# A change to a kernel

A Trainium2 kernel in raw Bass. Each change is traced through the code before it is run; then its result is given, and at the end why.

## The inputs

From the reference program:

~~~python
kernel_name = 'mk_early_fusion_embed_d4_tok_img768_r4_b00562'
~~~

The reference program's inputs, by name, type and shape:

~~~text
x: float32 [16, 3, 84, 84]
x_txt: int32 [16, 77]
L0_tok_conv_w: float32 [192, 3, 16, 16]
L0_tok_conv_b: float32 [192]
L0_tok_pos_table: float32 [1024, 192]
L0_txt_token_embeddings: float32 [50257, 192]
L0_attn_position_embeds: float32 [511, 192]
L0_attn_Wq: float32 [4, 48, 192]
L0_attn_Wk: float32 [4, 48, 192]
L0_attn_bk: float32 [768]
L0_attn_Wv: float32 [4, 48, 48]
L0_attn_bv: float32 [192]
L0_attn_r_kernel: float32 [192, 12, 64]
L0_attn_r_w_bias: float32 [12, 64]
L0_attn_r_r_bias: float32 [12, 64]
L0_attn_Wo: float32 [192, 192]
L0_attn_bo: float32 [192]
L0_attn_gamma: float32 [192]
L0_attn_beta: float32 [192]
L0_ffn_slots: float32 [64, 192]
L0_ffn_scale: float32 [64]
L0_ffn_fc1_weight: float32 [64, 192, 768]
L0_ffn_fc1_bias: float32 [64, 768]
L0_ffn_fc2_weight: float32 [64, 768, 192]
L0_ffn_fc2_bias: float32 [64, 192]
L0_ffn_norm_weight: float32 [192]
L1_attn_ln1_g: float32 [192]
L1_attn_ln1_b: float32 [192]
L1_attn_in_proj_w: float32 [192, 768]
L1_attn_conv_w: float32 [384, 4]
L1_attn_conv_b: float32 [384]
L1_attn_out_proj_w: float32 [384, 192]
L1_attn_ln2_g: float32 [192]
L1_attn_ln2_b: float32 [192]
L1_attn_qkv_w: float32 [192, 576]
L1_attn_qkv_b: float32 [576]
L1_attn_attn_proj_w: float32 [192, 192]
L1_attn_attn_proj_b: float32 [192]
L1_attn_ln3_g: float32 [192]
L1_attn_ln3_b: float32 [192]
L1_attn_ffn1_w: float32 [192, 768]
L1_attn_ffn1_b: float32 [768]
L1_attn_ffn2_w: float32 [768, 192]
L1_attn_ffn2_b: float32 [192]
L1_ffn_router_w: float32 [8, 192]
L1_ffn_w1: float32 [8, 512, 192]
L1_ffn_w2: float32 [8, 192, 512]
L2_attn_w_q: float32 [192, 768]
L2_attn_w_k: float32 [192, 768]
L2_attn_w_v: float32 [192, 768]
L2_attn_w_o: float32 [768, 192]
L2_attn_b_o: float32 [192]
L2_ffn_in_weight: float32 [768, 192]
L2_ffn_in_bias: float32 [768]
L2_ffn_out_weight: float32 [768, 192]
L3_attn_W_qkv: float32 [192, 576]
L3_attn_b_qkv: float32 [576]
L3_ffn_router_w: float32 [8, 192]
L3_ffn_w1: float32 [8, 192, 768]
L3_ffn_b1: float32 [8, 768]
L3_ffn_w2: float32 [8, 768, 192]
L3_ffn_b2: float32 [8, 192]
~~~

## The kernel

This version passes the check below. Parts that the changes do not touch are left out, as marked.

~~~python
from contextlib import ExitStack, contextmanager
import numpy as np
import concourse.bass as bass
from concourse import mybir
F32 = mybir.dt.float32
I32 = mybir.dt.int32
ACT = mybir.ActivationFunctionType
ALU = mybir.AluOpType
AX = mybir.AxisListType
NB = 16
T = 102
NPATCH = 25
# ... lines 13 to 52 left out
SBANKS, TBANKS, OBANKS, XBANKS, FBANKS = (0, 1), (2, 3), (4, 5), (6, 7), (2, 3, 6, 7)
# ... lines 54 to 92 left out
def build(nc, t, out, scratch, flat, notes):
# ... lines 94 to 96 left out
    with ctx:
        def sb(name, shape, dt=F32):
            return ctx.enter_context(nc.sbuf_tensor(name, shape, dt))
# ... lines 100 to 177 left out
        XS = [V[:].rearrange("p (b d) -> p b d", b=NB), SLOTS[0:T, 0:NB * D].rearrange("p (b d) -> p b d", b=NB)]
# ... lines 179 to 187 left out
        ident = sb("ident", [128, 128])
# ... lines 189 to 248 left out
        POS = [a0(T, HEADS, T) for _ in range(2)]
# ... lines 250 to 280 left out
        psum = [ctx.enter_context(nc.psum_tensor(f"bank{k}", [128, 512], F32)) for k in range(8)]
# ... lines 282 to 289 left out
        signal("patches_loaded", "ids_loaded", "words_loaded", "words_behind", "w0_loaded", "w1_loaded", "w2_loaded",
# ... lines 291 to 305 left out
               "bias_loaded", *(f"{w}_{x}{j}" for w in ("fc1", "fc2") for x in ("loaded", "used") for j in range(QRING)),
# ... lines 307 to 321 left out
        PROJBANK = OBANKS[1]
        SCORES, VALUES = (SBANKS + XBANKS[:1], SBANKS), (OBANKS[:1] + XBANKS[1:], OBANKS[:1])
# ... lines 324 to 339 left out
        def _(sp):
# ... lines 341 to 366 left out
            with at.loop(sp, NG) as g:
# ... lines 368 to 384 left out
                for _ in range(2):
# ... lines 386 to 470 left out
        def _(pool):
# ... lines 472 to 478 left out
            step(pool.memset(ident[:], 0.0))
            step(pool.affine_select(out=ident[:], in_=ident[:], compare_op=ALU.not_equal, fill=1.0, base=0,
# ... lines 481 to 500 left out
            def powers(n):
                for _ in range(n):
# ... lines 503 to 544 left out
            pool.tensor_copy(PICK.rearrange("p (s c) -> p s c", s=NSLOT), ident[0:NSLOT, 0:NSLOT].unsqueeze(2).to_broadcast([NSLOT, NSLOT, 32])
# ... lines 546 to 634 left out
        def _(dve):
# ... lines 636 to 642 left out
            def full(k):
                dve.wait_ge(sem[f"bank_full{k}"], at.take(f"bank_full{k}"))
                return psum[k]
# ... lines 646 to 654 left out
            def passed(banks, n=1):
                for _ in range(n):
# ... lines 657 to 699 left out
            def minima(n, pos):
                k = SCORES[pos][n % len(SCORES[pos])]
                dve.wait_ge(sem["scores_ready"], at.take("scores_ready"))
                scores = psum[k][0:T, 0:TU].rearrange("p (h t) -> p h t", h=HPU)
# ... lines 704 to 721 left out
            def attention(dv, pos, finish, between=None):
                for s in range(STEPS + 1):
                    n = s - 6
                    if 0 <= n < UNITS and av_filled(dv, n % UPB):
                        tile, k = 3 * av_place(dv, HPU * (n % UPB))[3], VALUES[pos][fill_of(dv, n) % len(VALUES[pos])]
                        dve.wait_ge(sem["values_ready"], at.take("values_ready"))
                        src = psum[k][:, 0:3 * T].rearrange("p (k t) -> p k t", k=3)
# ... lines 729 to 739 left out
            def values(v, dv, bias):
                per = 2 * D // dv
                v5 = by_head(dv)
                for first in range(0, GB * HEADS, per):
                    k = at.bank(OBANKS)
# ... lines 745 to 753 left out
            def pairs(consume):
                for first in range(0, GB, 2):
                    k = at.bank(OBANKS)
# ... lines 757 to 761 left out
            for k in SBANKS + OBANKS:
# ... lines 763 to 779 left out
            for g in range(NG):
                k = at.bank(OBANKS)
# ... lines 782 to 904 left out
            def slot_scores(g):
                k = at.bank(OBANKS)
# ... lines 907 to 910 left out
            def slot_minima(g):
                k = at.bank(SBANKS)
                dve.wait_ge(sem["scores_ready"], at.take("scores_ready"))
                o = psum[k][0:NSLOT, 0:TG].rearrange("p (b t) -> p b t", b=GB)
# ... lines 915 to 933 left out
            def hidden_columns():
                for half in range(2):
                    k = at.bank(SBANKS)
                    src = full(k)[:, 0:3 * 128].rearrange("p (f c) -> p f c", f=3)
                    free(dve.tensor_copy(HS[:, 3 * half:3 * half + 3, :], src), k)
            def slot_outputs():
                k = at.bank(OBANKS)
                free(dve.tensor_copy(YR, full(k)[:, 0:D]), k)
            def output_columns(q):
                k = at.bank(OBANKS)
# ... lines 944 to 955 left out
            for first in range(0, NB, 2):
                k = at.bank(OBANKS)
# ... lines 958 to 969 left out
            def convolve(g):
                for c in range(CT3):
                    dve.wait_ge(sem["gated"], at.take("gated"))
                    k = at.bank(SBANKS)
# ... lines 974 to 1019 left out
            def logits(g):
                k = at.bank(OBANKS)
# ... lines 1022 to 1054 left out
            def places(between=None):
# ... lines 1056 to 1058 left out
                k = at.bank(OBANKS)
# ... lines 1060 to 1086 left out
                k = at.bank(OBANKS)
                free(dve.tensor_copy(TABLE, full(k)[0:HALVES, 0:TILE // 2]), k)
                k = at.bank(OBANKS)
# ... lines 1090 to 1097 left out
            def experts(biases=None):
# ... lines 1099 to 1101 left out
                def turned_rows(i):
                    k = at.bank(SBANKS)
                    free(dve.tensor_copy(XTG[i % 2], full(k)[:, 0:2 * TILE]), k)
                def outputs(i):
                    k = at.bank(OBANKS)
# ... lines 1107 to 1138 left out
            k = at.bank(OBANKS)
# ... lines 1140 to 1162 left out
            def attend_3(g):
                for first in range(0, GB, 2):
                    k = at.bank(OBANKS)
# ... lines 1166 to 1170 left out
                k = at.bank(SBANKS)
# ... lines 1172 to 1193 left out
        def _(act):
# ... lines 1195 to 1198 left out
            def full(k):
                act.wait_ge(sem[f"bank_full{k}"], at.take(f"bank_full{k}"))
                return psum[k]
# ... lines 1202 to 1206 left out
            def mark(name):
                n = at.bank(MARKS)
                give(activation(amarked[:, n:n + 1], ident[0:1, 0:1], ACT.Copy), name)
            def turned(dst, scale=None, bias=None):
# ... lines 1211 to 1223 left out
            def expert_hidden(n, func, bias=None):
                give(activation(amarked[:, 0:1], ident[0:1, 0:1], func), "gelu_loaded")
# ... lines 1226 to 1246 left out
            def attention(pos=None):
                for s in range(UNITS + 4):
# ... lines 1249 to 1252 left out
                    if s < UNITS:
                        k = SCORES[bool(pos)][s % len(SCORES[bool(pos)])]
                        act.wait_ge(sem["probs_in"], at.take("probs_in"))
                        for j in range(HPU):
                            p = PB[s % 4][:, j, :]
                            last = activation(p, p if pos else psum[k][0:T, cols(j)], ACT.Exp, scale=-1.0,
# ... lines 1259 to 1273 left out
            with at.loop(act, NG) as g:
                turned(XT)
# ... lines 1276 to 1315 left out
            turned(XT)
            for g in range(NG):
                slot_exponentials(CW[g % 2], lambda bb: LG4[g % 2][:, bb, :], g % 2, T)
                if g + 1 < NG:
                    turned(XT)
                k = at.bank(SBANKS)
                slot_exponentials(DP[g % 2], lambda bb: psum[k][0:NSLOT, cols(bb)], 2 + g % 2, NSLOT)
# ... lines 1323 to 1349 left out
            with at.loop(act, NG) as g:
                turned(XT, g1[:, 0, :], b1[:, 0, :])
# ... lines 1352 to 1357 left out
            with at.loop(act, NG) as g:
                turned(XT, g1[:, 1, :], b1[:, 1, :])
# ... lines 1360 to 1372 left out
            with at.loop(act, NG) as g:
                turned(XT, g1[:, 2, :], b1[:, 2, :])
                hidden(FT, ACT.Gelu, lambda m: bf1[:, m:m + 1])
            def router_inputs():
                for g in range(NG):
                    turned(XT)
# ... lines 1379 to 1383 left out
            with at.loop(act, NG) as g:
                turned(XT)
# ... lines 1386 to 1394 left out
            with at.loop(act, NG) as g:
                turned(XT)
                hidden(FT, ACT.Gelu, lambda m: bi2[:, m:m + 1])
            with at.loop(act, NG) as g:
                turned(XT)
# ... lines 1400 to 1407 left out
        def _(pe):
            at = Count("pe", notes)
            def claim(banks, k=None):
                k = at.bank(banks) if k is None else k
                pe.wait_ge(sem[f"bank_free{k}"], at.now(f"bank_full{k}") + 1)
                return k, psum[k]
            def filled(ins, k):
                ins.then_inc(sem[f"bank_full{k}"], at.one(f"bank_full{k}"))
                return k, at.now(f"bank_full{k}")
            def moved(*fillings):
                for k, n in fillings:
                    pe.wait_ge(sem[f"bank_free{k}"], n + 1)
# ... lines 1420 to 1430 left out
            def turn_group(src, part_of):
                out = []
                for part in range(2):
                    k, p = claim(XBANKS)
                    for bb in range(GB):
                        last = pe.transpose(p[0:KD, cols(bb)], part_of(src, bb, part), ident[0:T, 0:T])
                    out.append(filled(last, k))
# ... lines 1438 to 1442 left out
            def xt(x=XN, part_of=halves):
                pe.wait_ge(sem["xn_ready"], at.take("xn_ready"))
                moved(*turn_group(x, part_of))
# ... lines 1446 to 1450 left out
            def pairs(pieces):
                out = []
                for first in range(0, GB, 2):
                    k, p = claim(OBANKS)
                    for bb in (first, first + 1):
                        last = product(p[0:T, (bb - first) * D:(bb - first + 1) * D], pieces(bb))
                    out.append(filled(last, k))
                return out
            def mlp(tiles, w1, x, w2):
                tokens = []
                for m in range(tiles):
                    k, p = claim(FBANKS)
                    last = product(p[:, 0:TG], [(w1[:, part, m * 128:(m + 1) * 128], x(part)) for part in range(2)])
                    tokens.append(filled(last, k))
                for first in range(0, GB, 2):
                    k, p = claim(OBANKS)
                    for bb in (first, first + 1):
                        for m in range(tiles):
                            if bb == 0:
                                moved(tokens[m])
                            last = pe.matmul(p[0:T, (bb - first) * D:(bb - first + 1) * D], HT[:, m, cols(bb)],
                                             w2[:, m, 0:D], start=m == 0, stop=m == tiles - 1)
                    filled(last, k)
            def attention(per_tile, dv, wo, v_moved, pos=None):
# ... lines 1475 to 1480 left out
                for s in range(STEPS):
                    if s < UNITS:
# ... lines 1483 to 1488 left out
                        for j in range(HPU):
                            tile = unit // per_tile * HPU + j
                            last = pe.matmul(psum[k][0:T, cols(j)], QT[:, tile, cols(bb)],
# ... lines 1492 to 1494 left out
                    for bb in range(GB):
                        for i in range(3):
# ... lines 1497 to 1501 left out
                            for m in range(i * parts // 3, (i + 1) * parts // 3):
                                last = pe.matmul(psum[PROJBANK][0:T, 0:D], OT[bb % 2][:, m, :], wo[:, m, :],
                                                 start=m == 0, stop=m == parts - 1)
                            if i == 2:
                                filled(last, PROJBANK)
                    n = s - 5
                    if 0 <= n < UNITS:
# ... lines 1509 to 1511 left out
                        if n == 0:
                            moved(*v_moved)
                        moved(pt_moved[n])
                        if f >= len(places) and (unit == 0 or av_filled(dv, unit - 1)):
                            taken(f - len(places))
                        for j in range(HPU):
                            h = HPU * unit + j
                            row, rows, tile, _ = av_place(dv, h)
                            last = pe.matmul(psum[k][row:row + rows, cols(tile)],
                                             by_head(dv)[:, bb * HEADS + h, :], PT[n % 2][:, j, :],
                                             start=True, stop=True)
                        if av_filled(dv, unit):
                            last.then_inc(sem["values_ready"], 1)
                    n = s - 3
                    if 0 <= n < UNITS:
                        pe.wait_ge(sem["probs_ready"], at.take("probs_ready"))
                        k, p = claim(TBANKS)
                        for j in range(HPU):
                            last = pe.transpose(p[0:T, cols(j)], PB[n % 4][:, j, :], ident[0:T, 0:T])
                        pt_moved[n] = filled(last, k)
                    if pos and s in POS_STEPS:
                        pos(2 + POS_STEPS.index(s) // 3, 2 * (POS_STEPS.index(s) % 3), 2)
                at.one("values_taken", fills(dv) * GB)
                at.one("exp_ready", len(banks))
            pe.wait_ge(sem["patches_loaded"], 64)
            for g in range(NG):
                k, p = claim(OBANKS)
                for n in range(KP // 128):
                    for j in range(GB):
                        last = pe.matmul(p[32 * j:32 * j + NPATCH, 0:D], patchT[:, n, g * GB + j, :], convT[:, n, :],
                                         start=n == 0, stop=n == KP // 128 - 1)
                f = filled(last, k)
            moved(f)
            pe.wait_ge(sem["constants_ready"], 1)
            pe.wait_ge(sem["xn_ready"], at.take("xn_ready"))
            k, p = claim(XBANKS)
            for part in range(2):
                last = pe.transpose(p[0:KD, part * NSLOT:(part + 1) * NSLOT], SL2[:, part * KD:(part + 1) * KD],
                                    ident[0:NSLOT, 0:NSLOT])
            filled(last, k)
            fresh.append(True)
            pe.wait_ge(sem["w0_loaded"], W0_LOADS)
            r_moved = []
            for p6 in range(6):
                k, p = claim(TBANKS)
                r_moved.append(filled(product(p[:, 0:NREL], [(rker[:, part, p6 * 128:(p6 + 1) * 128],
                                                              posT[:, part, :]) for part in range(2)]), k))
            moved(*r_moved[-2:])
            pe.wait_ge(sem["halves_cleared"], at.take("halves_cleared", 2))
            with at.loop(pe, NG) as g:
                xt()
                def project(w, p6):
                    k, p = claim(FBANKS)
                    part, c = p6 // 3, (p6 % 3) * 128
                    return filled(pe.matmul(p[:, 0:TG], w[:, part, c:c + 128], XT[:, part, :],
                                            start=True, stop=True), k)
                def pos(bb, first=0, n=len(POS_PAIRS), banks=XBANKS):
                    for pair in POS_PAIRS[first:first + n]:
                        k, p = claim(banks)
                        for j, h in enumerate(pair):
                            last = pe.matmul(p[0:T, j * NREL:(j + 1) * NREL], head(QR, h, 2, 64, cols(bb)),
                                             head(RT, h, 2, 64, slice(0, NREL)), start=True, stop=True)
                            if j == 0:
                                say_taken(last)
                        filled(last, k)
                q_moved = [project(wq0, p6) for p6 in range(4)]
                moved(*q_moved[0:2])
                pos(0, 0, 2, FBANKS)
                q_moved += [project(wq0, p6) for p6 in (4, 5)]
                moved(*q_moved[2:4])
                pos(0, 2, 2, FBANKS)
                moved(*q_moved[4:6])
                pos(0, 4, 2, FBANKS)
                pos(1, 0, 6, FBANKS)
                k_moved = [project(wk0, p6) for p6 in range(6)]
                v_moved = []
                for first in range(0, GB, 2):
                    k, p = claim(OBANKS)
                    for bb in (first, first + 1):
                        for part in range(2):
                            c = (bb - first) * D + part * KD
                            last = pe.matmul(p[0:T, c:c + KD], XT[:, part, cols(bb)], wv0[:, part, :],
                                             start=True, stop=True)
                    v_moved.append(filled(last, k))
                moved(*k_moved[-2:])
                attention(2, 16, wo0, v_moved, pos)
            def slot_logits(g):
                xt(XND[g])
                k, p = claim(OBANKS)
                for bb in range(GB):
                    last = product(p[0:T, bb * NSLOT:(bb + 1) * NSLOT], token_rows(XT, bb, slT, 0, NSLOT))
# ... lines 1603 to 1608 stand in the diff
                moved(logits)
                k = at.bank(SBANKS)
                pe.wait_ge(sem[f"bank_free{k}"], at.now(f"bank_full{k}") + 1)
# ... lines 1612 to 1631 stand in the diff
                    pe.matmul(p[:, c:c + NSLOT], x[:, bb, 0:128], DW[g % 2][:, bb, :], start=True, stop=True)
                for bb in range(GB):
                    c = GB * NSLOT + bb * NSLOT // 2
                    for odd in range(2):
# ... lines 1636 to 1641 stand in the diff
            def into_slots(q):
                j = q % QRING
                pe.wait_ge(sem[f"fc1_loaded{j}"], 48 * (q // QRING + 1))
                for c0, c1 in ((0, 512), (512, FF)):
                    k, p = claim(TBANKS)
                    o = p[:, 0:c1 - c0]
                    for r in range(RING):
                        s = RING * q + r
                        pe.matmul(o[32 * r:32 * r + 32], YTF[:, NB * s:NB * s + 32],
                                  FULL[j][:, r, c0:c1], start=True, stop=False)
                    for r in range(RING):
                        s, rows = RING * q + r, slice(64 * (r % 2), 64 * (r % 2) + 64)
                        pe.matmul(o[32 * r:32 * r + 32], YTH[rows, NB * (s // 2):NB * (s // 2) + 32],
                                  HALF[j][rows, r // 2, c0:c1], start=False, stop=False)
                    filled(pe.matmul(o, PICK[:, 128 * q:128 * q + 128], BIAS[:, c0:c1], start=False, stop=True), k)
            def out_of_slots(q):
                j = q % QRING
                pe.wait_ge(sem[f"fc2_loaded{j}"], (64 if j == 2 else 16) * (q // QRING + 1))
                moved(*hidden_in[q])
                k, p = claim(OBANKS)
                for f in range(FT):
                    for r in range(RING):
                        last = pe.matmul(p[32 * r:32 * r + 32, 0:D], HS[:, f, 32 * r:32 * r + 32],
                                         SECOND[j][r][:, f * D:(f + 1) * D], start=f == 0, stop=f == FT - 1)
                        if q + 1 < QUADS and f == 0 and r == 0:
                            last.then_inc(sem[f"fc1_used{(q + 1) % QRING}"], 1)
                slot_out[q] = filled(last, k)
            def turn_hidden(q):
                hidden_moved = [(k, at.now(f"bank_full{k}")) for k in TBANKS]
                moved(*hidden_moved)
                hidden_in[q] = []
                for part in range(2):
                    k, p = claim(SBANKS)
                    for f in range(3):
                        last = pe.transpose(p[:, f * 128:(f + 1) * 128],
                                            HR[:, (3 * part + f) * 128:(3 * part + f + 1) * 128], ident[:])
                        if part == 0 and f == 0 and q > 0:
                            last.then_inc(sem[f"fc2_used{(q - 1) % QRING}"], 1)
                        if part == 0 and f == 1 and q == 0:
                            last.then_inc(sem["fc1_used0"], 1)
                    hidden_in[q].append(filled(last, k))
            def turn_outputs(q):
                moved(slot_out[q])
                k, p = claim(OBANKS)
                for part in range(2):
                    last = pe.transpose(p[0:KD, part * 128:(part + 1) * 128], YR[:, part * KD:(part + 1) * KD],
                                        ident[:])
                    if part == 0 and q == QUADS - 1:
                        last.then_inc(sem[f"fc2_used{q % QRING}"], 1)
                return filled(last, k)
            hidden_in, slot_out = {}, {}
            pe.wait_ge(sem["yt_padded"], 3)
            pe.wait_ge(sem["bias_loaded"], 16)
            for q in range(QUADS + 1):
                if q < QUADS:
                    into_slots(q)
                if q > 0:
                    out_of_slots(q - 1)
                if q < QUADS:
                    turn_hidden(q)
                if q > 0:
                    y_moved = turn_outputs(q - 1)
            pe.wait_ge(sem[f"bank_free{y_moved[0]}"], at.now(f"bank_full{y_moved[0]}") + 1)
            y2 = {}
            for s in range(NB + 1):
                if s < NB:
                    k, p = claim(XBANKS)
                    for part in range(2):
                        last = pe.transpose(p[0:NSLOT, part * KD:(part + 1) * KD], Y2T[:, part, :, s],
                                            ident[0:KD, 0:KD])
                    y2[s] = filled(last, k)
                if s >= 1:
                    b = s - 1
                    moved(y2[b])
                    if b % 2 == 0:
                        k, p = claim(OBANKS)
                        kk = k
                    last = pe.matmul(psum[kk][0:T, (b % 2) * D:(b % 2 + 1) * D], CT[:, b, :], Y2[b % 2],
                                     start=True, stop=True)
                    if b % 2:
                        filled(last, kk)
            pe.wait_ge(sem["w1_loaded"], 16 * W1_LOADS)
            pe.wait_ge(sem["padded"], 1)
            def zeros_there(n):
                pe.wait_ge(sem["halves_cleared"], at.take("halves_cleared", n))
            def convolution_in():
                at.first_banks()
                xt()
                for c in range(CT3):
                    k, p = claim(SBANKS)
                    filled(product(p[:, 0:TG], two(win1, c * 128, (c + 1) * 128)), k)
                    k, p = claim(TBANKS)
                    filled(product(p[:, 0:TG], two(win1, INNER + c * 128, INNER + (c + 1) * 128)), k)
# ... lines 1735 to 1740 stand in the diff
                    convolution_in()
                    convolution_out(place)
            convolution_in()
            convolution_out(0)
            convolution_out(1)
            zeros_there(1)
            with at.loop(pe, NG) as g:
                xt()
                qk = []
                for dst in range(6):
                    k, p = claim(XBANKS)
                    qk.append(filled(product(p[:, 0:TG], two(wqk1, dst * 128, (dst + 1) * 128)), k))
                v_moved = pairs(lambda bb: token_rows(XT, bb, wqkv1, 2 * D, 3 * D))
                moved(*qk[-2:])
                attention(4, 16, wp1, v_moved)
            with at.loop(pe, NG) as g:
                xt()
                mlp(FT, wf1, lambda part: XT[:, part, :], wf2)
            def stay_busy(n):
                for _ in range(n):
                    pe.matmul(psum[SBANKS[0]][:, 0:128], ident[:], ident[:], start=True, stop=True)
            def router_inputs(w, layer):
                for g in range(NG):
                    pe.wait_ge(sem["xn_ready"], at.take("xn_ready"))
                    turned = turn_group(XS[layer][:, g * GB:(g + 1) * GB, :], in_twos)
                    stay_busy(3)
                    moved(*turned)
                    fresh.append(True)
                    k, p = claim(OBANKS)
                    for bb in range(GB):
                        last = product(p[0:T, bb * NE:(bb + 1) * NE], token_rows(XT, bb, w, 0, NE))
                    filled(last, k)
                    stay_busy(5)
            def ranks():
                stay_busy(18)
                pe.wait_ge(sem["mask_ready"], at.take("mask_ready"))
                k, p = claim(OBANKS)
                pe.matmul(p[0:T, 0:NE], ones[0:T, 0:T], COUNT, start=True, stop=True)
                filled(pe.matmul(p[0:T, NE:2 * NE], BEFORE, COUNT, start=True, stop=True), k)
                stay_busy(24)
            def tables():
                k, p = claim(OBANKS)
                for j in range(PICKS):
                    if j % 8 == 0:
                        pe.wait_ge(sem["names_ready"], at.take("names_ready"))
                        pe.wait_ge(sem["onehot_ready"], at.take("onehot_ready"))
                    last = pe.matmul(p[0:HALVES, 0:TILE // 2], NAMED[:, j, :], ONEHOT[:, j, :],
                                     start=j == 0, stop=j == PICKS - 1)
                moved(filled(last, k))
                k, p = claim(OBANKS)
                for h in range(2):
                    last = pe.matmul(p[64 * h:64 * h + 64, 0:TILES], TABLE,
                                     ident[0:HALVES, h * TILES:(h + 1) * TILES], start=True, stop=True)
                filled(last, k)
                stay_busy(14)
            def experts(n, layer):
                per, w2 = n // 128 // 2, second_weights(n // 128)
                turns, hidden, used = {}, {}, []
                pe.wait_ge(sem["second_loaded"], 16 * (layer + 1))
                pe.wait_ge(sem["experts_known"], at.take("experts_known"))
                def say_used(ins):
                    if used:
                        ins.then_inc(sem[f"expert_used{used.pop()}"], 1)
                def turn(i):
                    r = i % XRING
                    pe.wait_ge(sem[f"gathered{r}"], at.take(f"gathered{r}", 16))
                    k, p = claim(SBANKS)
                    say_used(pe.transpose(p[:, 0:TILE], XG[r][:, 0:TILE], ident[:]))
                    turns[i] = filled(pe.transpose(p[:, TILE:2 * TILE], XG[r][:, TILE:2 * TILE], ident[:]), k)
                def first(i):
                    r = i % WRING
                    pe.wait_ge(sem[f"expert_in{r}"], at.take(f"expert_in{r}", 48))
                    moved(turns[i])
                    x = XTG[i % 2]
                    banks = [claim(FBANKS) for _ in range(2)]
                    w_all, w_half = first_weights(r, n)
                    for m in range(per):
                        c = slice(m * 128, (m + 1) * 128)
                        for j, (k, p) in enumerate(banks):
                            pe.matmul(p[:, c], w_all[:, (j * per + m) * 128:(j * per + m + 1) * 128], x[:, 0:TILE],
# ... lines 1821 to 1825 left out
                    hidden[i] = [filled(last, k) for last, (k, p) in zip(both, banks)]
                    used.append(r)
                def second(i):
                    e = pe.value_load(EXPERTS[0:1, i:i + 1], min_val=0, max_val=NE - 1)
                    moved(*hidden[i])
                    k, p = claim(OBANKS)
# ... lines 1832 to 1835 left out
                    filled(last, k)
# ... lines 1837 to 1847 left out
            k, p = claim(OBANKS)
            filled(pe.matmul(p[0:T, 0:NB * NE], ones[0:T, 0:T], E1[0].rearrange("p b e -> p (b e)"),
# ... lines 1850 to 1855 left out
            with at.loop(pe, NG) as g:
                xt()
                qk = []
                for w in (wq2, wk2):
                    for p6 in range(6):
                        k, p = claim(XBANKS)
                        qk.append(filled(product(p[:, 0:TG], two(w, p6 * 128, (p6 + 1) * 128)), k))
                v_moved = []
                for bb in range(GB):
                    for c in range(0, FF, 2 * D):
                        k, p = claim(OBANKS)
                        v_moved.append(filled(product(p[0:T, 0:2 * D], token_rows(XT, bb, wv2, c, c + 2 * D)), k))
                moved(*qk[-2:])
# ... lines 1869 to 1872 left out
            with at.loop(pe, NG) as g:
                xt()
                qk = []
                for dst in range(4):
                    k, p = claim(XBANKS)
                    qk.append(filled(product(p[0:KD, 0:TG], two(wqkv3, dst * KD, (dst + 1) * KD)), k))
                v_moved = pairs(lambda bb: token_rows(XT, bb, wqkv3, 2 * D, 3 * D))
                moved(*qk[-2:])
                k, p = claim(SBANKS)
# ... lines 1882 to 1884 left out
                moved(*v_moved, filled(last, k))
# ... lines 1886 to 1965 left out
~~~

## The check

Each version is built for the chip and then run in the instruction-level simulator with its race detector on. The run must end, and the outputs must be finite and agree with the reference within bounds. A version can fail by a data race, a semaphore race, a deadlock, NaN or inf, wrong values, a read of memory that it has not written, or a refusal by the build. The simulator fills memory that was never written with NaN and refuses most reads of bytes that still belong to an earlier tile. The race detector takes semaphore waits and drains, with what follows from them, as order. Queue order serves between TensorE's matmuls and transposes, except in the row-tile case below; on another engine it does not order a compute instruction's write after an earlier compute instruction's read, whatever the distance. It also counts as data races, when nothing orders them, two engines on one PSUM bank and 32-partition quadrant, reads included; two matmuls from different row tiles of one tiling mode into one bank and quadrant; and two Pool instructions in which different Q7 cores both read or both write the same 16 partitions, the cores being counted from each operand's start partition. A wait on an engine's compute instruction covers its earlier compute instructions. Most reads of SBUF or PSUM bytes last written under another tensor's name are refused, padding included.

## Change 1, to the kernel above

~~~diff
--- before.py
+++ after.py
@@ -1603,6 +1603,10 @@
                 return filled(last, k)
             at.first_banks()
             at.one("exp_ready", 2 * NG)
+            def keep_clock(n):
+                for _ in range(n):
+                    pe.matmul(psum[OBANKS[0]][:, 384:512], ident[:], ident[:], start=True, stop=True)
+            keep_clock(16)
             logits = slot_logits(0)
             for g in range(NG):
                 x = XND[g]
@@ -1612,20 +1616,25 @@
                 for bb in range(GB):
                     last = pe.transpose(psum[k][0:NSLOT, cols(bb)], LG4[g % 2][:, bb, :], ident[0:T, 0:T])
                 last.then_inc(sem["scores_ready"], at.one("scores_ready"))
+                keep_clock(3)
                 if g + 1 < NG:
                     logits = slot_logits(g + 1)
+                keep_clock(3)
                 pe.wait_ge(sem["combine_in"], at.take("combine_in"))
                 k, p = claim(TBANKS)
                 pe.sem_inc(sem["tensor_passed"], 1)
                 for bb in range(GB):
                     last = pe.transpose(p[0:NSLOT, cols(bb)], CW[g % 2][:, bb, :], ident[0:T, 0:T])
                 filled(last, k)
+                keep_clock(3)
                 pe.wait_ge(sem["dispatch_in"], at.take("dispatch_in"))
                 k, p = claim(TBANKS)
                 pe.sem_inc(sem["tensor_passed"], 1)
                 for bb in range(GB):
                     last = pe.transpose(p[0:T, bb * NSLOT:(bb + 1) * NSLOT], DP[g % 2][:, bb, :], ident[0:NSLOT, 0:NSLOT])
-                moved(filled(last, k))
+                turned = filled(last, k)
+                keep_clock(3)
+                moved(turned)
                 k, p = claim(XBANKS)
                 for bb in range(GB):
                     c = bb * NSLOT
@@ -1636,6 +1645,7 @@
                         last = pe.matmul(p[64 * odd:64 * odd + 64, c:c + NSLOT // 2], x[:, bb, 128:D],
                                          DW[g % 2][:, bb, odd:NSLOT:2], start=True, stop=True)
                 y_moved = filled(last, k)
+                keep_clock(3)
             at.first_banks()
             last_bank = y_moved[0]
             pe.wait_ge(sem[f"bank_free{last_bank}"], at.now(f"bank_full{last_bank}") + 1)
@@ -1735,6 +1745,7 @@
             def convolution_out(place):
                 pe.wait_ge(sem["gated"], at.take("gated", CT3) + CT3)
                 pairs(lambda bb: token_rows(QT[:, CT3 * place:CT3 * place + CT3, :], bb, wout1))
+            keep_clock(14)
             convolution_in()
             with at.loop(pe, (NG - 2) // 2):
                 for place in range(2):
~~~

### Trace

1. The diff, hunk by hunk.
 - Hunk 1 defines `keep_clock(n)`: n TensorE matmuls of `ident` by `ident` into `psum[OBANKS[0]][:, 384:512]`, with `start=True`. `OBANKS` is `(4, 5)`, so the target is bank 4, 128 partitions, columns 384 to 511. It is called with 16 before `slot_logits(0)`.
 - Hunk 2 adds `keep_clock(3)` after the `scores_ready` transposes, after `slot_logits(g + 1)`, after the combine transposes and after the dispatch transposes. The dispatch fill is now named `turned`, and its `moved` comes after the added matmuls.
 - Hunk 3 adds `keep_clock(3)` after `y_moved = filled(last, k)`.
 - Hunk 4 adds `keep_clock(14)` before the first `convolution_in()`.
 - No semaphore is taken or raised by any of these, and no call goes through `claim`.

2. Legality of the operands. `ident` is a `[128, 128]` F32 SBUF tensor. The output is 128 fp32 columns ending at column 512, so it stays within one 2 KiB bank. `stay_busy` has the same operand shapes. All of `ident` is written on Pool by `memset` and `affine_select`, and TensorE has already executed `pe.wait_ge(sem["constants_ready"], 1)`. Where that semaphore is raised is left out, but earlier transposes already read `ident` after this wait up to row T. Nothing printed makes the build refuse.

3. Number of groups. `patches` matmuls place group members at `32 * j` for `j in range(GB)` within 128 partitions, so GB is at most 4. With `NB = 16` and `XND[g]` taken per group, NG is at least 4. `(NG - 2) // 2` as a loop count agrees with NG = 4. The loop therefore runs g = 0, 1, 2, 3, and `slot_logits` is called with 0 before it and with 1, 2, 3 in it.

4. Which bank does each `slot_logits` use? `claim(OBANKS)` calls `at.bank(OBANKS)`, and `at.first_banks()` stands just before the loop. The body of `Count` is left out; the names and two-bank tuples indicate rotation from the first bank. Inside the loop the other claims are `XBANKS` (in `xt` and the dispatch product), `SBANKS` and `TBANKS`. So `OBANKS` is drawn only by `slot_logits`: g = 0 gets bank 4, g = 1 gets 5, g = 2 gets 4, g = 3 gets 5. DVE's `slot_scores` draws `at.bank(OBANKS)` in the same sequence.

5. First trip, g = 0. `logits` is (4, n). `moved(logits)` waits for `bank_free4` to reach n + 1, so DVE has given bank 4 back. The transposes go to an `SBANKS` bank, then `keep_clock(3)` writes bank 4. Is a reader of bank 4 left? The only fill was the one that `moved` waited for, so this call is ordered. `slot_logits(1)` then fills bank 5, and the next `keep_clock(3)` writes bank 4, which is still free. The three calls further down in this trip also meet no unread fill of bank 4.

6. Middle trip, g = 1. `moved(logits)` waits on bank 5. The first `keep_clock(3)` writes bank 4, whose last DVE read is already covered. Then `logits = slot_logits(2)` claims bank 4, writes logits for four batches into partitions 0 to T-1 (102), and `filled(last, k)` raises `bank_full4`. The very next TensorE instructions are `keep_clock(3)`, three matmuls into bank 4.

7. What orders those three matmuls against the DVE read? DVE waits on `bank_full4`, which is raised at completion of the logits product; that covers earlier TensorE instructions, not later ones. From that moment DVE may read bank 4. On TensorE the wait that would cover the read is `moved(logits)`, which stands at the top of trip g = 2, after this call. Between `filled` and `keep_clock(3)` there is no wait at all.

8. Do the separate columns help? The logits occupy low columns and `keep_clock` writes 384 to 511. The Trainium skill's PSUM page says two engines on one bank and 32-partition quadrant collide whichever addresses they touch, disjoint columns included, and that the hardware does not stall. `keep_clock` writes all four quadrants, and the DVE read covers rows up to 102, which lies in all four. The separate columns therefore close nothing.

9. Could later waits in the trip order the remaining calls? After `pe.wait_ge(sem["combine_in"], ...)`, `keep_clock(3)` follows the combine transposes. Whether DVE's work behind `combine_in` comes after `slot_scores(2)` is in left-out lines. That does not matter for the call in step 7, which precedes every one of those waits.

10. Accumulation state. `start=True` on bank 4 clears has_written over the bank and quadrants. Is an accumulation group open there? Each call stands after a complete logits product, and the Trainium skill's TensorE page has matmuls complete in program order. The clear takes no partial sum. The dummy columns do not overlap logits if 4 * NSLOT is at most 384, a value left out.

11. `keep_clock(16)` before the loop. The attention phase uses bank 4 for `VALUES`, read by DVE under `values_ready`. The final projection presumably needs those values through `OT`, but its waits are in left-out lines. Left open.

12. `keep_clock(14)`. The combining loop over `NB` pairs batches, so 8 fills alternate between banks 4 and 5, one of the last two being in bank 4. After it only `w1_loaded` and `padded` are awaited; neither names a `bank_free` of bank 4. `moved(y2[7...15])` concerns XBANKS fills, and how their reads are interleaved is left out. This is a second likely unordered write.

13. Deadlock check. No count changes: `keep_clock` touches no semaphore, and `moved(turned)` awaits the same fill as before. Deferring it delays TensorE by three matmuls only.

14. Weighing. The certain fault is in trip g = 1: three TensorE writes to bank 4 right after `slot_logits(2)` hands that same bank to DVE, with no wait between. It does not depend on a schedule being unlucky, since the detector looks for order and none exists. Should the rotation start at bank 5 instead, `slot_logits(1)` or `slot_logits(3)` would meet the same call in bank 4. The forecast is a data race on a PSUM bank.

Verdict before the run: it fails with a data race (chance of passing: 4 in 100).

### Result

The version failed with a data race.

~~~text
PsumBankConflict: PSUM bank conflict (core 0): DVE READ(bank4) and the earlier PE WRITE(bank4) both use PSUM bank 4, partitions 0-31, and nothing orders them: the earlier instruction is PE instruction #1165 and engine DVE is only synchronized with PE instructions through #1148.
Prior Instruction I-11872 :  PE Matmult out=[dt.float32@bank4_set+384:[[512, 128], [1, 128]]] in=[dt.float32@ident_set:[[128, 128], [1, 128]], dt.float32@ident_set:[[128, 128], [1, 128]]] start_tensor_calc=True stop_tensor_calc=True tile_size=(128, 128) tile_position=(0, 0) 
Current Instruction I-4233 : DVE TensorTensor wait:S[bank_full4]>=8 out=[dt.float32@PT0_set:[[408, 102], [1, 256]]] in=[dt.float32@bank4_set:[[512, 102], [1, 256]], dt.float32@TS0_set:[[4, 102], [1, 4], [0, 64]]] op=AluOpType.mult  update:S[bank_free4]++1
~~~

## Trying a fix

Steps 6 and 7 found this fault. The DVE read behind `bank_full4>=8` is synchronized through PE #1148, the end of `slot_logits(2)`; PE write #1165 is 17 later, matching 3 + 4 + 3 + 4 + 3 dummies and transposes. Step 12's `keep_clock(14)` is likely the same slip.

~~~diff
--- before.py
+++ after.py
@@ -1604,7 +1604,8 @@
             at.first_banks()
             at.one("exp_ready", 2 * NG)
+            spare_bank = OBANKS[0]
             def keep_clock(n):
                 for _ in range(n):
-                    pe.matmul(psum[OBANKS[0]][:, 384:512], ident[:], ident[:], start=True, stop=True)
+                    pe.matmul(psum[spare_bank][:, 384:512], ident[:], ident[:], start=True, stop=True)
             keep_clock(16)
             logits = slot_logits(0)
@@ -1612,4 +1613,5 @@
                 x = XND[g]
                 moved(logits)
+                spare_bank = logits[0]
                 k = at.bank(SBANKS)
                 pe.wait_ge(sem[f"bank_free{k}"], at.now(f"bank_full{k}") + 1)
@@ -1746,4 +1748,5 @@
                 pe.wait_ge(sem["gated"], at.take("gated", CT3) + CT3)
                 pairs(lambda bb: token_rows(QT[:, CT3 * place:CT3 * place + CT3, :], bb, wout1))
+            spare_bank = y2[NB - 1][0]
             keep_clock(14)
             convolution_in()
~~~

In trip g the dummies write the bank that `moved(logits)` has just shown to be read, while `slot_logits(g + 1)` fills the other `OBANKS` bank. `keep_clock(14)` writes the bank covered by `moved(y2[15])`. No count or wait changes, so no new deadlock. `keep_clock(16)` stays on bank 4; the failing run went past it, but the order there rests on left-out waits. A reader of a spare bank in left-out lines is the remaining risk. Chance of passing: 88 in 100.

The patched version passed the check.

The pass shows that the race detector found no unordered access in the patched version; it was not run on a chip. The patch cures the fault and gives up no dummy matmul and no overlap: no wait was added. The move of `keep_clock(14)` was not tested alone, so its old place is not proven faulty; that part of the cause leaned on left-out lines. `keep_clock(16)` still writes bank 4, and what orders it there is left out.

## Why change 1 failed

The rule comes from the check and from the Trainium skill's PSUM page: two engines are kept apart by bank and 32-partition quadrant, so columns from 384 do not help. Before the change, each printed write to an `OBANKS` bank in this loop went through `claim`, whose wait covers the last reader.

A chip is exposed too: overlapping accesses raise `PSUM_COLLISION`, and reads mostly return wrong data (not run).

The trace in hindsight. The forecast was right, by the real cause. Steps 6 to 8 decided it. One clause is false: step 10 says that each call stands after a complete logits product, but `keep_clock(16)` stands before `slot_logits(0)`. The verdict does not rest on it.

Steps 6 and 14 pointed at the call right after the fill. That call is equally unordered, but the message likely names a later one, which step 9 left open. The message's read of 256 columns, four batches of 64 slots, settles step 10's open value, since 256 is below 384.

Step 11 rested on left-out lines. The patched version keeps `keep_clock(16)` on bank 4 and passed, so the detector found order there. Step 12's suspicion of `keep_clock(14)` on bank 4 stays open: no message names it, and the patched version sends that call to an `XBANKS` bank.

To carry over. When filler matmuls are added to keep TensorE busy, check at each call that every other engine's access to the target PSUM bank, in the 32-partition quadrants that the filler writes, is ordered against it; unused columns of that bank give no protection.
